# A change to a kernel

A Trainium2 kernel in raw Bass. Each change is traced through the code before it is run; then its result is given, and at the end why.

## The inputs

From the reference program:

~~~python
kernel_name = 'mk_xattn_ffn_d2_seqx_r8_f9e1e2'
~~~

The reference program's inputs, by name, type and shape:

~~~text
x: float32 [8, 128, 256]
ctx_2048: float32 [8, 128, 256]
L0_xattn_theta_w: float32 [64, 128]
L0_xattn_theta_b: float32 [64]
L0_xattn_phi_w: float32 [64, 128]
L0_xattn_phi_b: float32 [64]
L0_xattn_g_w: float32 [64, 128]
L0_xattn_g_b: float32 [64]
L0_xattn_ln_gamma: float32 [64, 256]
L0_xattn_ln_beta: float32 [64, 256]
L0_xattn_out_w: float32 [128, 64]
L0_xattn_out_b: float32 [128]
L0_ffn_w_gate: float32 [1024, 256]
L0_ffn_w_up: float32 [1024, 256]
L0_ffn_w_down: float32 [256, 1024]
L1_xattn_Wq: float32 [256, 256]
L1_xattn_bq: float32 [256]
L1_xattn_Wkv: float32 [256, 512]
L1_xattn_bkv: float32 [512]
L1_xattn_Wp: float32 [256, 256]
L1_xattn_bp: float32 [256]
L1_ffn_w1: float32 [1024, 256]
L1_ffn_b1: float32 [1024]
L1_ffn_gamma: float32 [1024]
L1_ffn_beta: float32 [1024]
L1_ffn_w2: float32 [256, 1024]
L1_ffn_b2: float32 [256]
~~~

## The kernel

This version passes the check below. Parts that the changes do not touch are left out, as marked.

~~~python
from contextlib import ExitStack
import numpy as np
import concourse.bass as bass
from concourse import mybir
ALU = mybir.AluOpType
ACT = mybir.ActivationFunctionType
AX = mybir.AxisListType
F32 = mybir.dt.float32
BF16 = mybir.dt.bfloat16
I16 = mybir.dt.int16
I32 = mybir.dt.int32
F16 = mybir.dt.float16
P = 128
T = 8
NP = T // 2
D = 256
F = 1024
FC = F // P
L = 64
H = 16
HD = D // H
NK = T * P
SLOT = 64
EPS = 1e-5
QMIN = 1e-8
# ... lines 26 to 46 stand in the diff
G_BANK = (1, 3, 7, 5)
K_BANK = (4, 3, 4, 3)
K_TR_BANK = (5, 5, 7, 5, 7, 5, 7, 5)
GATE_BANKS = (4, 5, 0, 1)
UP_BANKS = (6, 7, 2, 3)
ROWS = ["bq", "bk", "bp", "b2"]
WIDE_ROWS = ["b1", "gamma", "beta"]
def projected_at(u):
    t, r = divmod(u - PROJ_LAG, H)
    return t - 1 if r == 0 and 1 <= t < T else None
# ... lines 57 to 68 stand in the diff
    last = H + AV_LAG
    out = []
    for w in range(max(0, u - last), u):
        t, h = divmod(w, H)
        held = t >= 1 and h < 2 * AV_PAUSE
        if (H * t + AV_LAG + AV_PAUSE + h // 2 if held else w + AV_LAG) == u:
            out.append(w)
    return out
def build(nc, x, ctx_in, att_w, out_w, gam_bet, cols, ident, hada, blk, rows, wide_rows, w_gate, w_up, w_down,
          wq, wkv, wp, w1, w2, out):
    with ExitStack() as stack:
        def sb(name, shape, dt=F32):
            return stack.enter_context(nc.sbuf_tensor(name, shape, dt))
        def sem(name):
            return stack.enter_context(nc.semaphore(name))
# ... lines 84 to 93 left out
        idf = sb("idf", [P, P])
        idb = sb("idb", [P, P], BF16)
        idh = sb("idh", [P, P], F16)
# ... lines 97 to 105 left out
        stage = sb("stage", [P, 2, 2 * F])
        tern = sb("tern", [P, 5, 2 * F], BF16)
        wint = sb("wint", [P, 2 * F], I16)
# ... lines 109 to 121 left out
        kT = ra[:, 0:4096].bitcast(BF16).rearrange("p (j n) -> p j n", j=H // 2)
        qT = ra[:, 4096:8192].bitcast(BF16).rearrange("p (t j n) -> p t j n", t=T, j=H // 2)
        vq = ra[:, 8192:9216].bitcast(F16).rearrange("p (t n) -> p t n", t=T)
        rb = sb("rb", [P, 12 * 1024])
        ctxT = rb[:, 0:2048].rearrange("p (c n) -> p c n", c=2)
        vT = rb[:, 2048:4096].rearrange("p (c n) -> p c n", c=2)
        vi = rb[:, 4096:5120].bitcast(I16).rearrange("p (c n) -> p c n", c=2)
        vb = rb[:, 5120:6144].bitcast(BF16).rearrange("p (c n) -> p c n", c=2)
        kb = rb[:, 6144:6656]
        ki = rb[:, 6656:6912].bitcast(I16)
        kh = rb[:, 7168:7680]
        kr1 = rb[:, 7680:8192]
        k3 = [rb[:, 8192 + 1024 * b:9216 + 1024 * b].bitcast(BF16) for b in range(2)]
        thph = rb[:, 10240:12288].rearrange("p (j n) -> p j n", j=NP)
        inter = rb[:, 0:8192].rearrange("p (v c n) -> p v c n", v=2, c=FC)
# ... lines 137 to 144 stand in the diff
        oT = rb[:, 7168:7680].rearrange("p (b c n) -> p b c n", b=2, c=2)
        wide = rb[:, 4096:7168]
        rowv.update({n: wide[:, F * i:F * i + F] for i, n in enumerate(WIDE_ROWS)})
        hw = [ra[:, F * t:F * t + F] for t in range(T)]
        squares = rb[:, 0:512].bitcast(BF16)
        xq4 = stage[:, 0, 0:F].bitcast(BF16).rearrange("p (j n) -> p j n", j=NP)
        xqi = sb("xqi", [P, 2, 2 * D], I16)
        xqb = sb("xqb", [P, 2, 2 * D], BF16)
        xqT = sb("xqT", [P, 2, NK], BF16)
        sB = sb("sB", [P, NK])
        diag = sb("diag", [P, 2, P])
# ... lines 156 to 160 left out
        yi = sB[:, :].bitcast(I16).rearrange("p (b n) -> p b n", b=2)
# ... lines 162 to 168 left out
        ka = sb("ka", [P, 2 * H])
        ks = sb("ks", [P, 2 * H])
        kr = sb("kr", [P, 2 * H])
        sq = sb("sq", [P, T, H])
        va = sb("va", [P, 3, 2])
        nm = sb("nm", [P, 3])
        eb = sb("eb", [P, 3])
        es = sb("es", [P, 2, H])
        er = sb("er", [P, H])
        ps = stack.enter_context(nc.psum_tensor("ps", [P, 8 * 512], F32))
        def bank(b, n=1):
            return ps[:, b * 512:(b + n) * 512]
        def bank16(b):
# ... lines 182 to 187 stand in the diff
                                                    ("ld_att", "ld_const", "ld_row", "ld_kvw", "ld_qpw"))
        ld_wide, ld_ident = sem("ld_wide"), sem("ld_ident")
        ld_w = [sem(f"ld_w{i}") for i in range(5)]
        out_done = sem("out_done")
        const_set = sem("const_set")
        idb_set = sem("idb_set")
        xc_set = sem("xc_set")
        dve_link = sem("dve_link")
        pool_link = sem("pool_link")
        ln_stats, ln_rstd, ln_out = sem("ln_stats"), sem("ln_rstd"), sem("ln_out")
        w_abs, w_tot, w_scale, w_int, w_tern = (sem(n) for n in ("w_abs", "w_tot", "w_scale", "w_int", "w_tern"))
        a_thph, a_g, a_thph_sb, a_g_sb = sem("a_thph"), sem("a_g"), sem("a_thph_sb"), sem("a_g_sb")
        a_sc, a_max, a_exp, a_norm, a_pT, a_pT_act, a_pT_dve = (
            sem(n) for n in ("a_sc", "a_max", "a_exp", "a_norm", "a_pT", "a_pT_act", "a_pT_dve"))
        a_tx, a_tx_sb, a_mom, a_avg, a_var, a_rstd, a_h, a_w, a_x1 = (
            sem(n) for n in ("a_tx", "a_tx_sb", "a_mom", "a_avg", "a_var", "a_rstd", "a_h", "a_w", "a_x1"))
        c_t, c_t_sb, k_ps, k_hat, k_hi, k_three, k_tr, k_tr_sb = (
            sem(n) for n in ("c_t", "c_t_sb", "k_ps", "k_hat", "k_hi", "k_three", "k_tr", "k_tr_sb"))
        k_zero = sem("k_zero")
        v_ps, v_sb, v_q, v_tr, v_tr_sb = (sem(n) for n in ("v_ps", "v_sb", "v_q", "v_tr", "v_tr_sb"))
        tok_max, tok_inv, tok_int, xq_done, xq_tr, xq_tr_sb = (
            sem(n) for n in ("tok_max", "tok_inv", "tok_int", "xq_done", "xq_tr", "xq_tr_sb"))
        d_diag, sb_ps, sb_done = sem("d_diag"), sem("sb_ps"), sem("sb_done")
        gu_ps, g_scaled, g_silu, gu_out, mix_sum, mix_dif = (
            sem(n) for n in ("gu_ps", "g_scaled", "g_silu", "gu_out", "mix_sum", "mix_dif"))
        y_ps, y_scale, y_int, y_bf, y_tr, y_tr_sb, dn_ps, x2_done = (
            sem(n) for n in ("y_ps", "y_scale", "y_int", "y_bf", "y_tr", "y_tr_sb", "dn_ps", "x2_done"))
        q_pad = [sem(f"q_pad{b}") for b in range(2)]
        qz_zero = sem("qz_zero")
# ... lines 217 to 224 stand in the diff
            sem(n) for n in ("f_ps", "f_h", "f_gelu", "f_mean", "f_sq", "f_rstd", "f_norm", "f_gamma", "f_scale",
                             "f_int", "f_bf", "f_tr", "f_tr_sb", "f_dn", "f_out", "x3b"))
        f_sd = sem("f_sd")
        wp_set = sem("wp_set")
        x_d = x.rearrange("b p d -> p b d")
        c_d = ctx_in.rearrange("b p d -> p b d")
        o_d = out.rearrange("b p d -> p b d")
        w_d = [w_gate, w_up, w_down, w1, w2]
        GATE, UP, DOWN, W1, W2 = range(5)
        def tokens(n):
            return xqb[:, n % 2, :] if n < NP else xq4[:, n - NP, :]
# ... lines 236 to 240 left out
        def wslot(i):
            return stage[:, i % 2, :]
# ... lines 243 to 246 left out
        def _(sp):
            sp.dma_start(attw[:, :], att_w).then_inc(ld_att, 16)
            for j in range(NP):
                sp.dma_start(pair(xs, j), pair(x_d, j)).then_inc(ld_x[j], 16)
                sp.dma_start(pair(cx, j), pair(c_d, j)).then_inc(ld_c[j], 16)
            sp.dma_start(wkvs[:, :, :], wkv).then_inc(ld_kvw, 16)
            for i in range(2):
                sp.dma_start(wslot(i), w_d[i]).then_inc(ld_w[i], 16)
            sp.dma_start(wqs[:, :, :], wq).then_inc(ld_qpw, 16)
            sp.dma_start(wps[:, :, :], wp).then_inc(ld_qpw, 16)
            for i in range(2, 5):
# ... lines 258 to 273 stand in the diff
            sp.wait_ge(out_done, 16 * T)
        @block.gpsimd
        def _(pool):
            link_n = [0]
            def link(ins):
                link_n[0] += 1
                ins.then_inc(pool_link, 1)
                pool.wait_ge(pool_link, link_n[0])
            def rsqrt(src, tmp, dst, n, done):
                link(nc.gpsimd.tensor_scalar(tmp, src, EPS, 1.0, ALU.add, ALU.mult))
                nc.gpsimd.tensor_tensor(dst, tmp, mhalf[:, 0:n], ALU.pow).then_inc(done, 1)
# ... lines 285 to 291 left out
            pool.dma_start(row[:, :], rows.to_broadcast([P, row.shape[1]])).then_inc(ld_row, 16)
# ... lines 293 to 301 left out
            def k_parts(j):
                v = k3[j % 2].rearrange("p (a s d) -> p a s d", s=4, d=HD)
                pool.wait_ge(k_hi, j + 1)
                h3 = kh.rearrange("p (a d) -> p a d", d=HD)
                r3 = kr1.rearrange("p (a d) -> p a d", d=HD)
# ... lines 307 to 309 left out
            for b in range(2):
                v = k3[b].rearrange("p (a s d) -> p a s d", s=4, d=HD)
# ... lines 312 to 333 left out
                    nc.gpsimd.tensor_tensor(dst[:, :, 1], src[:, :, 0], src[:, :, 1], ALU.subtract).then_inc(mix_dif, 1)
            nc.gpsimd.memset(rb[:, 0:2048], 0.0).then_inc(qz_zero, 1)
            def x2_bp(j):
                pool.wait_ge(x2_done, 2 * j + 2)
                pool.wait_ge(ld_row, 16)
                nc.gpsimd.tensor_tensor(pair(x1, j), pair(x2, j),
                                        rowv["bp"].unsqueeze(1).to_broadcast([P, 2, D]), ALU.add).then_inc(x2b, 1)
            for j in range(NP):
                ln(2, j)
                if j < NP - 1:
                    x2_bp(j)
# ... lines 345 to 355 stand in the diff
                    x3_b2(projected_at(u - 3))
                tl = projected_at(u - 2)
                if tl is not None and tl % 2 == 1:
                    ln(3, tl // 2)
            def f_minus_mean(t):
                pool.wait_ge(f_gelu, t + 1)
                nc.gpsimd.tensor_scalar(fneg[:, t:t + 1], fsum[:, t:t + 1], -1.0 / F, None, ALU.mult).then_inc(f_mean, 1)
            def f_gammas(t):
                pool.wait_ge(f_norm, t + 1)
                pool.wait_ge(ld_wide, 16)
                nc.gpsimd.tensor_tensor(hw[t], hw[t], rowv["gamma"], ALU.mult).then_inc(f_gamma, 1)
# ... lines 367 to 383 left out
        def _(act):
            A = nc.scalar.activation
            act.dma_start(idf[:, :], ident).then_inc(ld_ident, 16)
# ... lines 387 to 392 left out
            nc.scalar.activation(idb[:, :], idf[:, :], ACT.Copy)
            nc.scalar.activation(idh[:, :], idf[:, :], ACT.Copy).then_inc(idb_set, 1)
            def thph_out(j):
# ... lines 396 to 398 left out
                A(thph[:, j, 0:D], b[:, 0:D], ACT.Identity, bias=col[:, 0:1])
                A(thph[:, j, D:2 * D], b[:, D:2 * D], ACT.Identity, bias=col[:, 1:2]).then_inc(a_thph_sb, 1)
            def exps(j):
# ... lines 402 to 404 left out
                for i in range(4):
                    ins = A(prob[:, j % 2, D * i:D * i + D], bank(PAIR_BANK[j], 2)[:, D * i:D * i + D], ACT.Exp,
                            bias=nmax[:, j, i:i + 1], accum_out=psm[:, j, i:i + 1])
                ins.then_inc(a_exp, 1)
            def pT_out(j):
# ... lines 410 to 412 left out
                A(probT[:, j % 2, 0:512], bank(PAIR_BANK[j]), ACT.Copy).then_inc(a_pT_act, 1)
            def tx_out(j):
                act.wait_ge(a_tx, j + 1)
                A(tx[:, j, :], bank(PAIR_BANK[j])[:, 0:D], ACT.Identity,
                  bias=col[:, 2:3]).then_inc(a_tx_sb, 1)
            def w_sums(i):
                act.wait_ge(ld_w[i], 16)
                A(tern[:, i, :], wslot(i), ACT.Abs, accum_out=wsum[:, i:i + 1]).then_inc(w_abs, 1)
            def w_round(i):
# ... lines 422 to 424 left out
                A(wint[:, :], wslot(i), ACT.Identity, scale=wrec[:, i:i + 1]).then_inc(w_int, 1)
            def ctxT_out(j):
                act.wait_ge(c_t, j + 1)
                A(ctxT[:, :, D * j:D * j + D], bank(4 + j % 2).rearrange("p (c n) -> p c n", c=2),
                  ACT.Copy).then_inc(c_t_sb, 1)
            def k_high(j):
# ... lines 431 to 434 left out
                v = k3[j % 2].rearrange("p (a s d) -> p a s d", s=4, d=HD)
                A(v[:, :, 0, :], kh.rearrange("p (a d) -> p a d", d=HD), ACT.Copy).then_inc(k_hi, 1)
            def kT_out(t):
                act.wait_ge(k_tr, t + 1)
                A(kT[:, :, P * t:P * t + P], bank16(K_TR_BANK[t]).rearrange("p (j n) -> p j n", j=H // 2),
                  ACT.Copy).then_inc(k_tr_sb, 1)
            def vT_out(c):
                act.wait_ge(v_ps, c + 1)
                A(vT[:, c, :], bank(4, 2), ACT.Identity, bias=col[:, 4 + c:5 + c]).then_inc(v_sb, 1)
# ... lines 444 to 482 left out
            def sB_out(j):
                act.wait_ge(sb_ps, j + 1)
                A(sB[:, D * j:D * j + D], bank(j % 2)[:, 0:D], ACT.Identity,
                  scale=wmean[:, GATE:GATE + 1]).then_inc(sb_done, 1)
            def silu(n):
# ... lines 488 to 490 left out
                A(sl[:, n % 2, :], gs[:, n % 2, :], ACT.Silu).then_inc(g_silu, 1)
            def y_round(t):
# ... lines 493 to 495 left out
                A(yi[:, t % 2, :], bank(2 * (t % 2), 2), ACT.Identity, scale=yqs[:, t:t + 1]).then_inc(y_int, 1)
# ... lines 497 to 507 left out
            def n_out(j):
                act.wait_ge(n_tr, j + 1)
                A(xn3T[:, :, D * j:D * j + D], bank(6).rearrange("p (c n) -> p c n", c=2),
                  ACT.Copy).then_inc(n_tr_sb, 1)
            def q_copies(j):
# ... lines 513 to 515 left out
                A(q4[j % 2].rearrange("p (a s d) -> p a s d", s=4, d=HD),
                  ki.rearrange("p (a d) -> p a d", d=HD).unsqueeze(2).to_broadcast([P, 2 * H, 4, HD]),
                  ACT.Copy).then_inc(q_four, 1)
            def yT_out(t):
                act.wait_ge(y_tr, t + 1)
                if t >= 2:
                    act.wait_ge(dn_ps, t - 1)
                A(yT[:, t % 2, :], bank16(4), ACT.Copy).then_inc(y_tr_sb, 1)
            def qT_out(t):
                act.wait_ge(q_tr, t + 1)
                A(qT[:, t, :, :], bank16(6).rearrange("p (j n) -> p j n", j=H // 2),
                  ACT.Copy).then_inc(q_tr_sb, 1)
            def o_out(t):
# ... lines 529 to 553 stand in the diff
                    o_out(tp)
            for t in range(T + 1):
                if t < T:
                    y_round(t)
                if t >= 1:
                    yT_out(t - 1)
                if t in N_TR:
                    n_out(N_TR[t])
                if t in Q_TR:
                    qT_out(Q_TR[t])
                if t in Q_PROJ and t < T:
                    q_copies(Q_PROJ[t])
            n_out(2)
            q_copies(1)
            qT_out(2)
            qT_out(3)
            q_copies(2)
            n_out(3)
            attention(0)
            qT_out(4)
            qT_out(5)
            q_copies(3)
            attention(1)
# ... lines 577 to 584 stand in the diff
                act.wait_ge(f_h, t + 1)
                A(hw[t], hw[t], ACT.Gelu, accum_out=fsum[:, t:t + 1]).then_inc(f_gelu, 1)
            def f_squares(t):
                act.wait_ge(f_mean, t + 1)
                if t >= 1:
                    act.wait_ge(f_sq, t)
                A(squares, hw[t], ACT.Square, bias=fneg[:, t:t + 1], accum_out=fsq[:, t:t + 1]).then_inc(f_sq, 1)
            def f_normalise(t):
                act.wait_ge(f_rstd, t + 1)
                A(hw[t], hw[t], ACT.Identity, bias=fnrs[:, t:t + 1], scale=frs[:, t:t + 1]).then_inc(f_norm, 1)
            def f_round(t):
# ... lines 596 to 598 left out
                A(yi[:, t % 2, :], hw[t], ACT.Identity, scale=yrc[:, t:t + 1]).then_inc(f_int, 1)
# ... lines 600 to 614 left out
        def _(dve):
# ... lines 616 to 681 left out
            def quantise_rows(psum, bias, factor, scale, out_i):
                link(V.tensor_tensor(kb.rearrange("p (b n) -> p b n", b=2), psum.rearrange("p (b n) -> p b n", b=2),
                                     bias.unsqueeze(1).to_broadcast([P, 2, D]), ALU.add))
                kb3 = kb.rearrange("p (a d) -> p a d", d=HD)
                link(V.tensor_reduce(ka[:, :], kb3, AX.X, ALU.max, apply_absolute_value=True))
                link(V.tensor_scalar(scale, ka[:, :], factor / 127.0, QMIN, ALU.mult, ALU.max))
                link(V.reciprocal(kr[:, :], scale))
                if factor != 1.0:
                    link(V.tensor_scalar(kr[:, :], kr[:, :], factor, None, ALU.mult))
                return V.tensor_tensor(out_i.rearrange("p (a d) -> p a d", d=HD), kb3,
                                       kr[:, :].unsqueeze(2).to_broadcast([P, 2 * H, HD]), ALU.mult)
            def k_quant(j):
# ... lines 694 to 698 left out
                V.tensor_tensor(kh.rearrange("p (a d) -> p a d", d=HD), ki.rearrange("p (a d) -> p a d", d=HD),
                                ks[:, :].unsqueeze(2).to_broadcast([P, 2 * H, HD]), ALU.mult).then_inc(k_hat, 1)
# ... lines 701 to 707 left out
            def v_out(c):
                dve.wait_ge(v_tr, c + 1)
                V.tensor_copy(vq[:, :, P * c:P * c + P],
                              bank16(5).rearrange("p (t n) -> p t n", t=T)).then_inc(v_tr_sb, 1)
# ... lines 712 to 715 left out
            def w_clip(i):
                dve.wait_ge(w_int, i + 1)
                V.tensor_scalar(tern[:, i, :], wint[:, :], 1.0, -1.0, ALU.min, ALU.max).then_inc(w_tern, 1)
# ... lines 719 to 736 left out
            def token_clip(n):
                dve.wait_ge(tok_int, n + 1)
                if 2 <= n < NP:
                    dve.wait_ge(xq_tr, n - 1)
# ... lines 741 to 746 left out
            def xqT_out(j, n, b):
                dve.wait_ge(xq_tr, n + 1)
                V.tensor_copy(xqT[:, :, D * j:D * j + D], b.rearrange("p (c n) -> p c n", c=2)).then_inc(xq_tr_sb, 1)
            def token_scales(j):
# ... lines 751 to 756 left out
                for i in range(2):
                    ins = V.tensor_scalar(diag[:, i, :], idf[:, :], sd[:, 2 * j + i:2 * j + i + 1], None, ALU.mult)
# ... lines 759 to 822 left out
            xqT_out(0, 0, bank16(6)[:, 0:512])
# ... lines 824 to 826 left out
            xqT_out(1, 1, bank16(6)[:, 0:512])
# ... lines 828 to 831 left out
            xqT_out(2, 2, bank16(6)[:, 0:512])
# ... lines 833 to 836 left out
            xqT_out(3, 3, bank16(6)[:, 0:512])
            token_scales(3)
            w_scales(3)
            def g_scale(n):
                hf, c = divmod(n, FC)
# ... lines 842 to 847 left out
            def gu_product(n):
                hf, c = divmod(n, FC)
# ... lines 850 to 892 left out
            def q_quant4(j):
                dve.wait_ge(q_ps, j + 1)
                if j >= 1:
                    dve.wait_ge(q_four, j)
                quantise_rows(bank(7), rowv["bq"], 0.25, sq[:, 2 * j:2 * j + 2, :].rearrange("p t h -> p (t h)"),
                              ki).then_inc(q_int, 1)
            def scale_wp():
                dve.wait_ge(ld_qpw, 32)
                for k in range(2):
                    ins = V.tensor_scalar(wps[:, k, :], wps[:, k, :], va[:, 1, k:k + 1], FP16_UNIT, ALU.mult, ALU.mult)
                ins.then_inc(wp_set, 1)
            def o_sums(t):
                dve.wait_ge(s_exp, H * t + H)
                if t >= 1:
                    dve.wait_ge(o_norm, t)
                V.reciprocal(er[:, :], es[:, t % 2, :]).then_inc(o_inv, 1)
            def o_scale(t):
# ... lines 910 to 926 stand in the diff
                                ALU.mult).then_inc(f_sd, 1)
            def attention(u):
                if u < U:
                    dve.wait_ge(s_ps, u + 1)
                    if u >= 3:
# ... lines 932 to 940 stand in the diff
                    o_sums((u - SUM_LAG) // H - 1)
                if projected_at(u) is not None:
                    o_residual(projected_at(u))
                for step in range(2, 9):
                    tl = projected_at(u - step)
                    if tl is None or tl % 2 == 0:
                        continue
                    j = tl // 2
                    if step == 2:
                        dve.wait_ge(x3_done, tl + 1)
                        ln_statistics(3, j, x3)
# ... lines 952 to 978 left out
                if t in Q_PROJ:
                    q_quant4(Q_PROJ[t])
                if t == 1:
                    scale_wp()
            y_residual(7)
            x2_statistics(3)
            q_quant4(2)
            ln_apply(2, 3, x2)
            attention(0)
            attention(1)
            q_quant4(3)
# ... lines 990 to 997 stand in the diff
                dve.wait_ge(f_sd, t // 2 + 1)
                V.scalar_tensor_tensor(out=hw[t], in0=bank(WIDE_BANK[t % 2], 2), scalar=sd[:, t:t + 1],
                                       in1=rowv["b1"], op0=ALU.mult, op1=ALU.add).then_inc(f_h, 1)
            def f_scales(t):
                dve.wait_ge(f_gamma, t + 1)
                link(V.tensor_tensor(hw[t], hw[t], rowv["beta"], ALU.add))
                c = slice(t, t + 1)
                link(V.tensor_reduce(ymx[:, c], hw[t], AX.X, ALU.max, apply_absolute_value=True))
                link(V.tensor_scalar(ycl[:, c], ymx[:, c], EPS, None, ALU.max))
                link(V.reciprocal(nmr[:, c], ycl[:, c]))
                V.tensor_scalar(fac[:, c], ycl[:, c], wmean[:, W2:W2 + 1], 1.0 / 127.0, ALU.mult, ALU.mult)
# ... lines 1009 to 1014 left out
            def fT_out(t):
                dve.wait_ge(f_tr, t + 1)
                if t >= 2:
                    dve.wait_ge(f_dn, t - 1)
                V.tensor_copy(yT[:, t % 2, :], bank16(t % 2)).then_inc(f_tr_sb, 1)
            def f_residual(t):
                dve.wait_ge(f_dn, t + 1)
                dve.wait_ge(x3b, t + 1)
                V.scalar_tensor_tensor(out=xn[:, t, :], in0=bank(6 + t % 2)[:, 0:D],
                                       scalar=fac[:, t:t + 1], in1=x1[:, t, :], op0=ALU.mult,
                                       op1=ALU.add).then_inc(f_out, 1)
            f_bias(0)
            for t in range(T + 5):
                if 2 <= t < T:
                    f_bias(t)
# ... lines 1030 to 1036 stand in the diff
                if t == 1:
                    ln_apply(3, NP - 1, x3)
# ... lines 1039 to 1045 stand in the diff
                    f_to_bf(t - 3)
                if 4 <= t < T + 4:
                    fT_out(t - 4)
                if t >= 5:
                    f_residual(t - 5)
        @block.tensor
        def _(pe):
            M = nc.tensor.matmul
            TR = nc.tensor.transpose
            def project(j):
                if j == 0:
# ... lines 1057 to 1062 left out
                for i in range(2):
                    M(b[L * i:L * i + L, 0:D], attw[:, 0:L], cx[:, 2 * j + i, :], start=True, stop=True)
                for i in range(2):
                    ins = M(b[L * i:L * i + L, D:2 * D], attw[:, L:2 * L], xn[:, 2 * j + i, :], start=True, stop=True)
                ins.then_inc(a_thph, 1)
            def values1(j):
# ... lines 1069 to 1071 left out
                for i in range(2):
                    for s in range(2):
                        o = (2 * i + s) * L
                        ins = M(g[:, o:o + L], xn[:, 2 * j + i, P * s:P * s + P], attw[:, 2 * L:3 * L],
                                start=True, stop=True)
                ins.then_inc(a_g, 1)
            def scores1(j):
# ... lines 1079 to 1083 left out
                for i in range(2):
                    r = slice(L * i, L * i + L)
                    for s in range(2):
                        o = (2 * i + s) * D
                        ins = M(b[:, o:o + D], thph[r, j, P * s:P * s + P], thph[r, j, D:2 * D], start=True, stop=True)
                ins.then_inc(a_sc, 1)
            def prob_transposes(j):
                pe.wait_ge(a_norm, j + 1)
                b = bank(PAIR_BANK[j], 2)
                for i in range(2):
                    for s in range(2):
                        for c in range(2):
                            o = (2 * i + s) * D + P * c
                            ins = TR(b[:, o:o + P], prob[:, j % 2, (2 * i + c) * D + P * s:(2 * i + c) * D + P * s + P],
                                     idf[:, :])
                ins.then_inc(a_pT, 1)
            def attend1(j):
# ... lines 1101 to 1104 left out
                for i in range(2):
                    for s in range(2):
                        ins = M(b[L * i:L * i + L, :], gsb[:, j, (2 * i + s) * L:(2 * i + s) * L + L],
                                probT[:, j % 2, (2 * i + s) * D:(2 * i + s) * D + D], start=(s == 0), stop=(s == 1))
                ins.then_inc(a_tx, 1)
            def average(j):
                pe.wait_ge(a_mom, j + 1)
                pe.wait_ge(ld_const, 80)
                M(bank(PAIR_BANK[j] + 1)[:, 0:2], half_mean[:, :], mvt[:, j, :], start=True,
                  stop=True).then_inc(a_avg, 1)
            def project_out(j):
                pe.wait_ge(a_h, j + 1)
                for i in range(2):
                    r = slice(L * i, L * i + L)
                    ins = M(bank(PAIR_BANK[j] + i)[:, 0:D], outw[r, :], hh[r, j, :], start=True, stop=True)
                ins.then_inc(a_w, 1)
            def token_transposes(j, n, b):
                pe.wait_ge(xq_done, n + 1)
                if 1 <= n < NP:
                    pe.wait_ge(xq_tr_sb, n)
                for c in range(2):
                    for i in range(2):
                        ins = TR(b[:, D * c + P * i:D * c + P * i + P], tokens(n)[:, D * i + P * c:D * i + P * c + P],
                                 idb[:, :])
                ins.then_inc(xq_tr, 1)
            def gate_scale(j):
# ... lines 1131 to 1135 left out
                for i in range(2):
                    ins = M(bank(j % 2)[:, P * i:P * i + P], ones[:, :], diag[:, i, :], start=True, stop=True)
                ins.then_inc(sb_ps, 1)
            def ctx_transposes(j):
# ... lines 1140 to 1143 left out
                for c in range(2):
                    for i in range(2):
                        ins = TR(bank(4 + j % 2)[:, D * c + P * i:D * c + P * i + P], cx[:, 2 * j + i, P * c:P * c + P],
                                 idf[:, :])
                ins.then_inc(c_t, 1)
            def v_project(c):
# ... lines 1150 to 1156 left out
                for hf in range(2):
                    for k in range(2):
                        ins = M(bank(4 + hf), wkvs[:, k, D + P * c:D + P * c + P],
                                ctxT[:, k, 512 * hf:512 * hf + 512], start=(k == 0), stop=(k == 1))
                ins.then_inc(v_ps, 1)
            def v_transposes(c):
# ... lines 1163 to 1167 left out
                for t in range(T):
                    ins = TR(bank16(5)[:, P * t:P * t + P], vb[:, c, P * t:P * t + P], idb[:, :])
                ins.then_inc(v_tr, 1)
            def k_project(j):
                if j == 0:
                    pe.wait_ge(v_sb, 2)
                elif j == 1:
# ... lines 1175 to 1177 left out
                for i in range(2):
                    t = 2 * j + i
                    for k in range(2):
                        ins = M(bank(K_BANK[j])[:, D * i:D * i + D], ctxT[:, k, P * t:P * t + P], wkvs[:, k, 0:D],
                                start=(k == 0), stop=(k == 1))
                ins.then_inc(k_ps, 1)
            def head_transposes(t, src, b, ready, freed, freed_at, done):
# ... lines 1185 to 1188 left out
                for jj in range(H // 2):
                    o = (t % 2) * 1024 + jj * P
                    ins = TR(b[:, jj * P:jj * P + P], src[:, o:o + P], idb[:, :])
                ins.then_inc(done, 1)
            def k_transposes(j):
                for t in (2 * j, 2 * j + 1):
# ... lines 1195 to 1198 left out
                    head_transposes(t, k3[j % 2], bank16(K_TR_BANK[t]), k_three, k_tr_sb, t if t < 3 else t - 1, k_tr)
            def w_total(i):
# ... lines 1201 to 1206 left out
                M(bank(2)[:, i:i + 1], ones[:, :], wsum[:, i:i + 1], start=True, stop=True).then_inc(w_tot, 1)
# ... lines 1208 to 1248 left out
            token_transposes(0, 0, bank16(6)[:, 0:512])
            k_project(3)
            average(3)
            token_transposes(1, 1, bank16(6)[:, 0:512])
# ... lines 1253 to 1255 left out
            token_transposes(2, 2, bank16(6)[:, 0:512])
# ... lines 1257 to 1260 left out
            token_transposes(3, 3, bank16(6)[:, 0:512])
            gate_scale(2)
            gate_scale(3)
            def gate_up(n):
                hf, c = divmod(n, FC)
# ... lines 1266 to 1272 left out
                for w, b in ((GATE, GATE_BANKS), (UP, UP_BANKS)):
                    for k in range(2):
                        ins = M(bank(b[n % 4]), tern[:, w, F * k + P * c:F * k + P * c + P],
                                xqT[:, k, 512 * hf:512 * hf + 512], start=(k == 0), stop=(k == 1))
                ins.then_inc(gu_ps, 1)
            def hadamard(t):
# ... lines 1279 to 1284 left out
                for c in range(FC):
                    ins = M(bank(2 * (t % 2), 2)[:, P * c:P * c + P], mixes[hf][:, c, P * (t % 4):P * (t % 4) + P],
                            h128[:, :], start=True, stop=True)
                ins.then_inc(y_ps, 1)
            def wide_transposes(t, ready, freed, ring, b, done):
# ... lines 1290 to 1292 left out
                for c in range(FC):
                    ins = TR(b[:, P * c:P * c + P], yb[:, t % 2, P * c:P * c + P], idb[:, :])
                ins.then_inc(done, 1)
            def down(t, w, ready, freed, ring, b, done):
# ... lines 1297 to 1299 left out
                for c in range(FC):
                    ins = M(b, yT[:, t % 2, P * c:P * c + P], tern[:, w, D * c:D * c + D], start=(c == 0),
# ... lines 1302 to 1317 left out
            def n_transposes(j):
                pe.wait_ge(ln_out, 2 * NP + j + 1)
                bank_6_read()
                for c in range(2):
                    for i in range(2):
                        ins = TR(bank(6)[:, D * c + P * i:D * c + P * i + P], xn[:, 2 * j + i, P * c:P * c + P],
                                 idf[:, :])
                ins.then_inc(n_tr, 1)
                in_bank_6[0] += 1
            def q_project(j):
# ... lines 1328 to 1331 left out
                for i in range(2):
                    t = 2 * j + i
                    for k in range(2):
                        ins = M(bank(7)[:, D * i:D * i + D], xn3T[:, k, P * t:P * t + P], wqs[:, k, :],
                                start=(k == 0), stop=(k == 1))
                ins.then_inc(q_ps, 1)
            def q_transposes(t):
                bank_6_read()
                head_transposes(t, q4[(t // 2) % 2], bank16(6), q_four, None, 0, q_tr)
                in_bank_6[1] += 1
            def scores(u):
                t, h = divmod(u, H)
                if h == 0:
                    pe.wait_ge(q_pad[t % 2], 32 * (t // 2 + 1))
                if u < 2:
                    pe.wait_ge(y_int, T - 1 + u)
                if u == 2:
                    pe.wait_ge(y_tr_sb, T)
                    pe.wait_ge(x2_done, T)
                if u >= 3:
                    pe.wait_ge(s_exp, u - 2)
                for hf in range(2):
# ... lines 1354 to 1384 stand in the diff
                    pe.wait_ge(o_tr_sb, t + 1)
                ins = M(bank(7)[:, D:2 * D], oT[:, t % 2, k, :], wps[:, k, :], start=(k == 0), stop=(k == 1))
                if k == 1:
                    ins.then_inc(p_ps, 1)
            def widen(t):
                pe.wait_ge(xq_tr_sb, NP + t // 2 + 1)
                if t >= 2:
                    pe.wait_ge(f_h, t - 1)
                for hf in range(2):
                    for k in range(2):
                        ins = M(bank(WIDE_BANK[t % 2] + hf), xqT[:, k, P * t:P * t + P],
                                tern[:, W1, F * k + 512 * hf:F * k + 512 * hf + 512], start=(k == 0), stop=(k == 1))
                ins.then_inc(f_ps, 1)
            for t in range(T + 1):
# ... lines 1399 to 1402 left out
                if t >= 1:
                    if t == 1:
                        pe.wait_ge(w_tern, 3)
                    wide_transposes(t - 1, y_bf, y_tr_sb, 1, bank16(4), y_tr)
# ... lines 1407 to 1415 left out
            q_transposes(2)
            q_transposes(3)
            for u in range(FIRST):
                scores(u)
            n_transposes(3)
            q_project(3)
            q_transposes(4)
            q_transposes(5)
            scores(3)
            q_transposes(6)
            q_transposes(7)
            scores(4)
# ... lines 1428 to 1440 stand in the diff
                if boundary_at(u, O_TR_LAG) is not None:
                    o_transposes(boundary_at(u, O_TR_LAG))
                for k in range(2):
                    if boundary_at(u, O_PROJ_LAG + k) is not None:
# ... lines 1445 to 1459 stand in the diff
            for t in range(2, T + 5):
# ... lines 1461 to 1467 stand in the diff
                    pe.wait_ge(xq_tr_sb, 2 * NP)
                if t >= 5:
                    down(t - 5, W2, f_tr_sb, f_out, 2, bank(6 + (t - 5) % 2)[:, 0:D], f_dn)
def kernel(**inputs):
    import concourse.bacc as bacc
    from concourse.bass_utils import run_bass_kernel_spmd
    a = {k: np.ascontiguousarray(v) for k, v in inputs.items()}
    f32 = np.float32
    def chunks(w, n):
        return np.ascontiguousarray(w.reshape(n, P, -1).transpose(1, 0, 2))
    def twice(v):
# ... lines 1479 to 1485 left out
    arrays = {
# ... lines 1487 to 1496 left out
        "wide_rows": np.concatenate([a[row_of[n]] for n in WIDE_ROWS])[None, :],
# ... lines 1498 to 1506 left out
    args = [nc.dram_tensor(k, v.shape, mybir.dt.from_np(v.dtype), kind="ExternalInput").ap() for k, v in arrays.items()]
# ... lines 1508 to 1511 left out
~~~

## The check

Each version is built for the chip and then run in the instruction-level simulator with its race detector on. The run must end, and the outputs must be finite and agree with the reference within bounds. A version can fail by a data race, a semaphore race, a deadlock, NaN or inf, wrong values, a read of memory that it has not written, or a refusal by the build. The simulator fills memory that was never written with NaN and refuses most reads of bytes that still belong to an earlier tile.

## Change 1, to the kernel above

~~~diff
--- before.py
+++ after.py
@@ -26,21 +26,23 @@
 LN255 = float(np.log(255.0))
 FP16_UNIT = 2.0 ** 24
 U = T * H
-MOVE_LAG = 1
+MOVE_LAG = 2
 TR_LAG = 3
-AV_LAG = 4
-O_LAG = 4
-AV_PAUSE = 4
-RINGS = 6
+AV_LAG = 7
+O_LAG = 7
+AV_PAUSE = 2
+E_RING = 8
+R_RING = 10
+ON_TENSOR = (1, 4, 12, 15)
 N_STAT, N_APPLY, N_TR, Q_PROJ = {3: 0, 5: 1, 7: 2}, {4: 0, 6: 1, 8: 2}, {5: 0, 7: 1}, {6: 0, 8: 1}
 Q_TR = {7: 0, 8: 1}
 FIRST = 3
 SUM_LAG = 3
-PROJ_LAG = 7
-O_OUT_LAG = 3
-O_TR_LAG = 5
-O_PROJ_LAG = 6
-TOKEN_BANKS = (0, 1, 6, 7)
+PROJ_LAG = 14
+O_OUT_LAG = 8
+O_TR_LAG = 9
+O_PROJ_LAG = 12
+TOKEN_BANKS = (0, 1, 0, 7)
 WIDE_BANK = (4, 2)
 PAIR_BANK = (0, 2, 6, 0)
 THPH_BANK = (0, 2, 6, 4)
@@ -57,12 +59,12 @@
 def boundary_at(u, lag):
     t, r = divmod(u - lag, H)
     return t - 1 if r == 0 and 1 <= t < T else None
-def by_vector(w):
-    return w % 3 == 2
-def moved_by_vector(w):
-    return sum(by_vector(i) for i in range(w + 1))
-def moved_by_scalar(w):
-    return w + 1 - moved_by_vector(w)
+def by_tensor(w):
+    return w % H in ON_TENSOR
+def turned_by_tensor(w):
+    return sum(by_tensor(i) for i in range(w + 1))
+def turned_by_dma(w):
+    return sum(not by_tensor(i) for i in range(w % R_RING, w + 1, R_RING))
 def attended_at(u):
     if u >= U:
         return [u - AV_LAG]
@@ -137,8 +139,9 @@
         mixed = rb[:, 8192:12288].rearrange("p (c n) -> p c n", c=FC)
         mixes = [ra[:, 4096:8192].rearrange("p (c n) -> p c n", c=FC), mixed]
         xn3T = rb[:, 2048:4096].rearrange("p (c n) -> p c n", c=2)
-        esc = [rb[:, 8192 + 512 * b:8704 + 512 * b].bitcast(I16) for b in range(3)]
-        rT = [tern[:, b // 2, 1024 * (b % 2):1024 * (b % 2) + 1024].bitcast(F16) for b in range(RINGS)]
+        esc = [rb[:, 8192 + 512 * b:8704 + 512 * b].bitcast(I16) for b in range(E_RING)]
+        rT = [tern[:, b // 2, 1024 * (b % 2):1024 * (b % 2) + 1024].bitcast(F16) for b in range(6)]
+        rT += [stage[:, 1, 512 * b:512 * b + 512].bitcast(F16) for b in range(R_RING - 6)]
         q4 = [rb[:, 4096 + 1024 * b:5120 + 1024 * b].bitcast(BF16) for b in range(2)]
         qz = [rb[:, 1024 * b:1024 * b + 1024].bitcast(BF16).rearrange("p (j e n) -> p j e n", e=2, n=P) for b in range(2)]
         osb = rb[:, 2048:4096].rearrange("p (t n) -> p t n", t=T)
@@ -182,6 +185,8 @@
             return bank(b).bitcast(BF16)
         def half_bank(b):
             return bank(b).bitcast(F16)
+        def token_bank(j):
+            return bank16(TOKEN_BANKS[j])[:, 512 * (j == 2):512 * (j == 2) + 512]
         ld_x = [sem(f"ld_x{j}") for j in range(NP)]
         ld_c = [sem(f"ld_c{j}") for j in range(NP)]
         ld_att, ld_const, ld_row, ld_kvw, ld_qpw = (sem(n) for n in
@@ -217,8 +222,9 @@
         n_tr, n_tr_sb, q_ps, q_four, q_tr, q_tr_sb = (
             sem(n) for n in ("n_tr", "n_tr_sb", "q_ps", "q_four", "q_tr", "q_tr_sb"))
         q_int = sem("q_int")
-        s_ps, s_max, s_bias, s_exp, s_tr, s_moved_act, s_moved_dve, s_av = (
-            sem(n) for n in ("s_ps", "s_max", "s_bias", "s_exp", "s_tr", "s_moved_act", "s_moved_dve", "s_av"))
+        s_ps, s_max, s_bias, s_exp, s_tr, s_moved, s_av = (
+            sem(n) for n in ("s_ps", "s_max", "s_bias", "s_exp", "s_tr", "s_moved", "s_av"))
+        s_turned = [sem(f"s_turned{b}") for b in range(R_RING)]
         o_inv, o_norm, o_tr, o_tr_sb, p_ps, x3_done, x2b = (
             sem(n) for n in ("o_inv", "o_norm", "o_tr", "o_tr_sb", "p_ps", "x3_done", "x2b"))
         f_ps, f_h, f_gelu, f_mean, f_sq, f_rstd, f_norm, f_gamma, f_scale, f_int, f_bf, f_tr, f_tr_sb, f_dn, f_out, x3b = (
@@ -258,16 +264,29 @@
                 sp.wait_ge(w_int, i - 1)
                 sp.dma_start(wslot(i), w_d[i]).then_inc(ld_w[i], 16)
             sp.wait_ge(qz_zero, 1)
-            for t in range(T):
-                if t == T // 2:
-                    sp.wait_ge(q_four, NP)
-                    sp.dma_start(wide, wide_rows.to_broadcast([P, wide.shape[1]])).then_inc(ld_wide, 16)
+            def pad_queries(t):
                 sp.wait_ge(q_tr_sb, t + 1)
                 if t >= 2:
                     sp.wait_ge(s_ps, H * (t - 1))
                 for e in range(2):
                     r = slice(SLOT * e, SLOT * e + SLOT)
                     sp.dma_start(qz[t % 2][r, :, e, :], qT[r, t, :, :]).then_inc(q_pad[t % 2], 16)
+            def turn(u):
+                sp.wait_ge(s_exp, u + 1)
+                if u >= R_RING:
+                    sp.wait_ge(s_av, u - R_RING + 1)
+                sp.dma_start_transpose(rT[u % R_RING].rearrange("p (c n) -> p c n", c=T),
+                                       esc[u % E_RING].bitcast(F16)).then_inc(s_turned[u % R_RING], 16)
+            pad_queries(0)
+            pad_queries(1)
+            for u in range(U):
+                if not by_tensor(u):
+                    turn(u)
+                if u == H // 2:
+                    sp.wait_ge(q_four, NP)
+                    sp.dma_start(wide, wide_rows.to_broadcast([P, wide.shape[1]])).then_inc(ld_wide, 16)
+                if u % H == 1 and 2 <= u // H + 1 < T:
+                    pad_queries(u // H + 1)
             for t in range(T):
                 sp.wait_ge(f_out, t + 1)
                 sp.dma_start(o_d[:, t, :], xn[:, t, :]).then_inc(out_done, 16)
@@ -345,11 +364,14 @@
             def x3_b2(t):
                 pool.wait_ge(x3_done, t + 1)
                 nc.gpsimd.tensor_tensor(x1[:, t, :], x3[:, t, :], rowv["b2"], ALU.add).then_inc(x3b, 1)
-            for u in range(U):
+            def bias(u):
                 t, h = divmod(u, H)
                 pool.wait_ge(s_max, u + 1)
                 nc.gpsimd.tensor_scalar(eb[:, u % 3:u % 3 + 1], nm[:, u % 3:u % 3 + 1], sq[:, t, h:h + 1],
                                         LN255, ALU.mult, ALU.add).then_inc(s_bias, 1)
+            for u in range(U + 3):
+                if u < U:
+                    bias(u)
                 if u == H:
                     x2_bp(NP - 1)
                 if projected_at(u - 3) is not None:
@@ -529,25 +551,28 @@
                 act.wait_ge(o_tr, t + 1)
                 if t >= 2:
                     act.wait_ge(p_ps, t - 1)
-                A(oT[:, t % 2, :, :], bank(7)[:, D:2 * D].rearrange("p (c n) -> p c n", c=2),
+                A(oT[:, t % 2, :, :], bank(7)[:, 0:D].rearrange("p (c n) -> p c n", c=2),
                   ACT.Copy).then_inc(o_tr_sb, 1)
             def move(w):
-                act.wait_ge(s_tr, w + 1)
-                if w >= RINGS:
-                    act.wait_ge(s_av, w - RINGS + 1)
-                A(rT[w % RINGS].bitcast(I32), bank(6).bitcast(I32), ACT.Copy).then_inc(s_moved_act, 1)
+                act.wait_ge(s_tr, turned_by_tensor(w))
+                if w >= R_RING:
+                    act.wait_ge(s_av, w - R_RING + 1)
+                A(rT[w % R_RING].bitcast(I32), bank(7).bitcast(I32), ACT.Copy).then_inc(s_moved, 1)
             def attention(u):
                 if u < U:
                     t, h = divmod(u, H)
                     act.wait_ge(s_bias, u + 1)
-                    if u >= 3:
-                        act.wait_ge(s_tr, u - 2)
+                    v = u - E_RING
+                    if v >= 0 and by_tensor(v):
+                        act.wait_ge(s_tr, turned_by_tensor(v))
+                    elif v >= 0:
+                        act.wait_ge(s_turned[v % R_RING], 16 * turned_by_dma(v))
                     if h == 0 and t >= 2:
                         act.wait_ge(o_norm, t - 1)
-                    A(esc[u % 3], bank(2 * (u % 3), 2), ACT.Exp, bias=eb[:, u % 3:u % 3 + 1], scale=sq[:, t, h:h + 1],
+                    A(esc[u % E_RING], bank(2 * (u % 3), 2), ACT.Exp, bias=eb[:, u % 3:u % 3 + 1], scale=sq[:, t, h:h + 1],
                       accum_out=es[:, t % 2, h:h + 1]).then_inc(s_exp, 1)
                 w = u - MOVE_LAG
-                if u >= FIRST and w < U and not by_vector(w):
+                if 0 <= w < U and by_tensor(w):
                     move(w)
                 tp = boundary_at(u, O_OUT_LAG)
                 if tp is not None:
@@ -577,8 +602,6 @@
             qT_out(6)
             attention(2)
             qT_out(7)
-            move(0)
-            move(1)
             for u in range(FIRST, U + MOVE_LAG):
                 attention(u)
             def gelu(t):
@@ -910,17 +933,12 @@
                 dve.wait_ge(s_av, H * t + H)
                 dve.wait_ge(o_inv, t + 1)
                 V.tensor_tensor(osb[:, t, :].rearrange("p (h d) -> p h d", h=H),
-                                bank(7)[:, 0:D].rearrange("p (h d) -> p h d", h=H),
+                                bank(6)[:, 0:D].rearrange("p (h d) -> p h d", h=H),
                                 er[:, :].unsqueeze(2).to_broadcast([P, H, HD]), ALU.mult).then_inc(o_norm, 1)
             def o_residual(t):
                 dve.wait_ge(p_ps, t + 1)
                 dve.wait_ge(x2b, t // 2 + 1)
                 V.tensor_tensor(x3[:, t, :], bank(7)[:, D:2 * D], x1[:, t, :], ALU.add).then_inc(x3_done, 1)
-            def move(w):
-                dve.wait_ge(s_tr, w + 1)
-                if w >= RINGS:
-                    dve.wait_ge(s_av, w - RINGS + 1)
-                V.tensor_copy(rT[w % RINGS].bitcast(F32), bank(6)).then_inc(s_moved_dve, 1)
             def token_scale(j):
                 tj = slice(2 * j, 2 * j + 2)
                 V.tensor_scalar(sd[:, tj], am[:, tj], wmean[:, W1:W1 + 1], 1.0 / 127.0, ALU.mult,
@@ -932,9 +950,6 @@
                         dve.wait_ge(s_bias, u - 2)
                     V.tensor_reduce(nm[:, u % 3:u % 3 + 1], bank(2 * (u % 3), 2), AX.X, ALU.max,
                                     negate=True).then_inc(s_max, 1)
-                w = u - TR_LAG
-                if 0 <= w < U and by_vector(w):
-                    move(w)
                 if u >= H + O_LAG and (u - O_LAG) % H == 0:
                     o_scale((u - O_LAG) // H - 1)
                 if u >= H + SUM_LAG and (u - SUM_LAG) % H == 0:
@@ -990,8 +1005,8 @@
             attention(2)
             for u in range(FIRST, U + O_LAG):
                 attention(u)
-            for j in (0, 1):
-                xqT_out(j, NP + j, bank16(TOKEN_BANKS[j])[:, 0:512])
+            for j in range(NP - 1):
+                xqT_out(j, NP + j, token_bank(j))
             dve.wait_ge(ld_wide, 16)
             def f_bias(t):
                 dve.wait_ge(f_ps, t + 1)
@@ -1030,7 +1045,6 @@
                 if t == 0:
                     f_bias(1)
                     o_scale(T - 1)
-                    xqT_out(2, NP + 2, bank16(TOKEN_BANKS[2])[:, 0:512])
                     o_residual(T - 1)
                     dve.wait_ge(x3_done, T)
                     ln_statistics(3, NP - 1, x3)
@@ -1039,7 +1053,7 @@
                     quantise_tokens(NP - 1, 127.0, 2 * NP - 1)
                     token_scale(NP - 1)
                 if t == 3:
-                    xqT_out(NP - 1, 2 * NP - 1, bank16(TOKEN_BANKS[NP - 1])[:, 0:512])
+                    xqT_out(NP - 1, 2 * NP - 1, token_bank(NP - 1))
                 if 2 <= t < T + 2:
                     f_scales(t - 2)
                 if 3 <= t < T + 3:
@@ -1354,31 +1368,34 @@
                     ins = M(bank(2 * (u % 3) + hf), qz[t % 2][:, h // 2, h % 2, :], kT[:, h // 2, 512 * hf:512 * hf + 512],
                             start=True, stop=True)
                 ins.then_inc(s_ps, 1)
-            def moved(u):
-                if by_vector(u):
-                    pe.wait_ge(s_moved_dve, moved_by_vector(u))
-                else:
-                    pe.wait_ge(s_moved_act, moved_by_scalar(u))
             def round_transposes(u):
+                t, h = divmod(u, H)
                 pe.wait_ge(s_exp, u + 1)
-                if u >= 1:
-                    moved(u - 1)
+                if t >= 1 and h + TR_LAG > O_TR_LAG:
+                    pe.wait_ge(x3_done, t)
+                if turned_by_tensor(u) >= 2:
+                    pe.wait_ge(s_moved, turned_by_tensor(u) - 1)
                 for c in range(T):
-                    ins = TR(half_bank(6)[:, P * c:P * c + P], esc[u % 3].bitcast(F16)[:, P * c:P * c + P], idh[:, :])
+                    ins = TR(half_bank(7)[:, P * c:P * c + P], esc[u % E_RING].bitcast(F16)[:, P * c:P * c + P],
+                             idh[:, :])
                 ins.then_inc(s_tr, 1)
             def attend(u):
                 t, h = divmod(u, H)
-                moved(u)
+                if by_tensor(u):
+                    pe.wait_ge(s_moved, turned_by_tensor(u))
+                else:
+                    pe.wait_ge(s_turned[u % R_RING], 16 * turned_by_dma(u))
                 if h == 0 and t >= 1:
-                    pe.wait_ge(x3_done, t)
+                    pe.wait_ge(o_norm, t)
                 for c in range(T):
-                    ins = M(bank(7)[:, HD * h:HD * h + HD], rT[u % RINGS][:, P * c:P * c + P],
+                    ins = M(bank(6)[:, HD * h:HD * h + HD], rT[u % R_RING][:, P * c:P * c + P],
                             vq[:, c, HD * h:HD * h + HD], start=(c == 0), stop=(c == T - 1))
                 ins.then_inc(s_av, 1)
             def o_transposes(t):
                 pe.wait_ge(o_norm, t + 1)
+                pe.wait_ge(s_moved, turned_by_tensor(min(H * (t + 1) + O_TR_LAG - TR_LAG, U - 1)))
                 for c in range(2):
-                    ins = TR(bank(7)[:, D + P * c:D + P * c + P], osb[:, t, P * c:P * c + P], idf[:, :])
+                    ins = TR(bank(7)[:, P * c:P * c + P], osb[:, t, P * c:P * c + P], idf[:, :])
                 ins.then_inc(o_tr, 1)
             def o_project(t, k):
                 if k == 0:
@@ -1428,13 +1445,13 @@
             pe.wait_ge(q_tr_sb, T)
             pe.wait_ge(q_four, NP)
             pe.wait_ge(wp_set, 1)
-            round_transposes(0)
-            round_transposes(1)
-            attend(0)
-            for u in range(TR_LAG + 2, U + AV_LAG):
+            for w in range(FIRST + 2 - TR_LAG):
+                if by_tensor(w):
+                    round_transposes(w)
+            for u in range(FIRST + 2, U + AV_LAG):
                 if u < U:
                     scores(u)
-                if u - TR_LAG < U:
+                if u - TR_LAG < U and by_tensor(u - TR_LAG):
                     round_transposes(u - TR_LAG)
                 for w in attended_at(u):
                     attend(w)
@@ -1445,15 +1462,14 @@
                         o_project(boundary_at(u, O_PROJ_LAG + k), k)
                 if u == U + 1:
                     pe.wait_ge(s_exp, U - 1)
-                    for j in (0, 1):
-                        token_transposes(j, NP + j, bank16(TOKEN_BANKS[j])[:, 0:512])
+                    for j in range(NP - 1):
+                        token_transposes(j, NP + j, token_bank(j))
                 if u == U + 2:
                     pe.wait_ge(w_tern, 5)
                     widen(0)
                 if u == U + 3:
                     pe.wait_ge(s_exp, U)
                     widen(1)
-            token_transposes(2, NP + 2, bank16(TOKEN_BANKS[2])[:, 0:512])
             o_transposes(T - 1)
             o_project(T - 1, 0)
             o_project(T - 1, 1)
@@ -1461,7 +1477,7 @@
                 if t < T:
                     widen(t)
                 if t == 3:
-                    token_transposes(NP - 1, 2 * NP - 1, bank16(TOKEN_BANKS[NP - 1])[:, 0:512])
+                    token_transposes(NP - 1, 2 * NP - 1, token_bank(NP - 1))
                 if 4 <= t < T + 4:
                     wide_transposes(t - 4, f_bf, f_tr_sb, 2, bank16(t % 2), f_tr)
                 if t == 5:
~~~

### Trace

1. Hunks in order.
- Constants: MOVE_LAG 2, AV_LAG/O_LAG 7, AV_PAUSE 2, E_RING 8, R_RING 10, ON_TENSOR, PROJ_LAG 14, O_OUT/O_TR/O_PROJ lags 8/9/12, TOKEN_BANKS (0,1,0,7).
- Helpers: `by_tensor`, `turned_by_tensor`, `turned_by_dma`.
- Buffers: eight `esc`, ten `rT` (four in `stage[:,1]`), `token_bank`.
- Semaphores: `s_moved` and ten `s_turned` replace the two moved counters.
- Sync: `pad_queries`, `turn` (DMA transpose), the wide load at u=8.
- Pool: loop extended to U+3.
- Scalar: o_out reads bank 7 0:D; moves; waits for `esc` slots.
- Vector: o_scale reads bank 6, moves are dropped, three xqT_out follow the loop.
- Tensor: transposes in bank 7, attend in bank 6, three token transposes at u=U+1.

2. Space. `esc[7]` ends at 8192+4096=12288, exactly the size of `rb`. It overlaps `mixed`, read by hadamard(4..7). Scalar runs y_round(7), after y_ps, before any exp, so those reads are over. `rT[9]` ends at 2048 of `stage[:,1,:]`, which has 2F=2048 words. Each slot has 1024 fp16. Semaphores stay below the 256 on the core, of which some are reserved.

3. Can `rT` overwrite live weights? turn(0) writes tern[0] after s_exp>=1, hence after scores(0), which follows the gate/up matmuls. turn(5) writes tern[2] after scores(5), and scores(2) waited on x2_done T, so `down` is finished. turn(6) writes stage[1] after exp(6); the printed Scalar sequence from the y loop on has no w_round, so W1's round must come earlier. Its call sits in omitted lines, as do any other aliases of stage[1].

4. Is the DMA transpose legal? It is issued from SP, on 2-byte data, 128 rows by 1024 columns, with SBUF as destination. The Trainium skill's DMA page requires HWDGE, a 2-byte dtype, a partition count that is a multiple of 16, and one transposing stream at a time. All turns are on SP. Output [p,c,n] matches the eight per-block TR results that attend expects.

5. Slot counts. u=0: s_turned[0] reaches 16, attend(0) waits 16. u=10: s_av>=1, then 32. u=20: slot 0, h=4, by tensor, uses s_moved instead. turned_by_dma(30) counts 0,10,30 = 3, so 48. Each later turn of a slot waits for the attend that consumed the previous contents, so no two DMAs in flight share a semaphore. exp(8) waits s_turned[0]>=16; exp(9) waits s_tr>=1 for v=1. The last tensor turn, 127, is number 32.

6. Attend order. For t=1, h=0,1 fall at u=25, h=2,3 at 26, h=4 at 27; h=15 of tile 0 falls at 22. At u=128 w=121, and at 134 w=127. The order is monotone, so the s_av counts hold.

7. Does SP stall scores? After turn(17) it pads tile 2, needing s_ps>=16 and q_tr_sb>=3; scores(32) comes later. Tile 7 is padded after u=97. The wide load at u=8 overwrites q4, but turn(8) required s_exp>=9 and scores(8) follows q_transposes(7). Both uses are ordered.

8. Bank 7 for a middle tile, relative to 16t: transposes h=1,4 at 4 and 7, moved by Scalar at 3 and 6. o_transposes at 9 waits for `turned_by_tensor(16t+6)`, covering both moves. o_project runs at 12 and 13; the tensor turns there would be h=9,10, neither in ON_TENSOR, so no `start` or transpose splits the accumulation. h=12 is transposed at 15 and waits x3_done>=t, produced by Vector at 14. Scalar's move(12) at 14 waits for that transpose, while scores(16t+15) needs only exp(16t+12). No cycle.

9. Bank 6: PE waits q_tr_sb T before its loop; h=0 of each later tile waits o_norm>=t, after o_scale read the bank at lag 7. For the last tile, o_sums(7) is at 131, inside range(135), and o_scale(7) follows separately. Pool reaches x3_b2(6) at u=129, which U+3 covers.

10. Late tokens. TOKEN_BANKS puts j=0 in bank 0 columns 0:512 and j=2 in bank 0 columns 512:1024 of bf16; j=1 is in bank 1. PE issues all three back to back after s_exp>=127, and exp(126) has indeed released banks 0 and 1. The three outputs do not overlap in bytes.

11. Does anything keep Vector's read of j=0 away from PE's write of j=2? `xqT_out(0, 4, ...)` waits xq_tr>=5, met as soon as token_transposes(0) completes. The guard `if 1 <= n < NP: pe.wait_ge(xq_tr_sb, n)` skips n=6, leaving only xq_done>=7. Vector's last wait before it is s_exp>=128 in o_sums(7), and exp(127) depends only on scores(127), earlier than the token transposes. So neither direction is ordered: PE may write bank 0 while Vector reads it, in the same partitions. The PSUM page of the Trainium skill says TensorE write and VectorE read of one bank and quadrant collide even on disjoint columns, and asks for semaphores by bank. Earlier, tokens 0..3 sharing bank 6 did have the xq_tr_sb guard, and the old late banks were all different.

12. Likely timing: PE's twelve transposes start near the end of exp(126), while Vector waits for exp(127), roughly a microsecond more. The overlap may never occur in simulated time, and a detector working on bytes alone would see disjoint ranges.

13. widen(0) at U+2 waits xq_tr_sb>=5; Vector's tail needs nothing later from PE, so it proceeds. widen(1) at U+3 has s_exp>=128. `hw[0]` covers kT only after the last scores; vq at 8192 is untouched.

14. Weighing: rings, counts, bank 7 and the hand-overs close. The one open place is bank 0 at the tail, shared by token_transposes(2) and xqT_out(0) with no semaphore between them. It depends on schedule and on judging by bank, so the forecast is a bank conflict, with a pass nearly as likely.

Verdict before the run: it fails with a data race (chance of passing: 46 in 100).

### Result

The version failed with a data race.

~~~text
PsumBankConflict: PSUM bank conflict (core 0): DVE READ(ps) and the earlier PE WRITE(ps) both use PSUM bank 0, partitions 0-31, and nothing orders them: the earlier instruction is PE instruction #2137 and engine DVE is only synchronized with PE instructions through #2129.
Prior Instruction I-5930 :  PE Matmult out=[dt.bfloat16@ps_set+896:[[8192, 128], [1, 128]]] in=[dt.bfloat16@idb_set:[[128, 128], [1, 128]], dt.bfloat16@stage_set+1408:[[8192, 128], [1, 128]]] start_tensor_calc=True stop_tensor_calc=True is_transpose=True tile_size=(128, 128) tile_position=(0, 0)  update:S[xq_tr]++1
Current Instruction I-2988 : DVE TensorCopy wait:S[xq_tr]>=5 out=[dt.bfloat16@xqT_set:[[2048, 128], [1024, 2], [1, 256]]] in=[dt.bfloat16@ps_set:[[8192, 128], [1, 512]]]  update:S[xq_tr_sb]++1
  Fil
~~~

## Trying a fix

Step 11 found it. PE #2137 is `token_transposes(2, NP + 2, ...)`, whose bfloat16 columns 896 on lie in bank 0. The DVE TensorCopy is `xqT_out(0, ...)`, ordered by `xq_tr>=5` only through #2129. PE must wait for that read, `xq_tr_sb` 5.

~~~diff
--- before.py
+++ after.py
@@ -1137,4 +1137,6 @@
                 if 1 <= n < NP:
                     pe.wait_ge(xq_tr_sb, n)
+                if n == NP + 2:
+                    pe.wait_ge(xq_tr_sb, NP + 1)
                 for c in range(2):
                     for i in range(2):
~~~

Token 6 now enters bank 0 only after Vector's fifth `xqT_out` has read it. A deadlock is the new risk: Vector reaches that read after `o_sums(7)`, which needs exp(127) and so `scores(127)`, already issued; `attend(123)` and the last round transposes are not needed for it. `widen(0)` waits for the same count soon after. The tail past this message is less tested, but its hand-overs of banks 0, 6 and 7 appear ordered. Chance of passing: 84 in 100.

The patched version passed the check.

The patched version passed the check; it was not run on a chip. The patch cures the fault: group 6's write to bank 0 now follows Vector's read of group 4. It gives up issuing the three token groups back to back, and with PE in order the work behind group 6 waits too; the shared bank and the new rings stay.

## Why change 1 failed

The deciding rule is on the Trainium skill's PSUM page: a TensorE write and a VectorE read of one bank and quadrant at once raise `PSUM_COLLISION`, disjoint columns included. Before the change the late groups 4, 5 and 6 used banks 0, 1 and 6, so no read of one shared a bank with another's write. A chip would be harmed whenever the two overlap in time.

The trace in hindsight. The forecast was right; steps 10 and 11 decided it. Two details of step 11 are inexact: in `o_sums(7)` the wait for `o_norm` >= 7 follows the one for `s_exp` >= 128, though Vector raises `o_norm` itself, and exp(127) also waits for `s_bias` and `s_turned`, neither of which depends on the late token groups. Its conclusion stands. Step 7 has a false detail: `by_tensor(17)` is true, so SP issues no `turn(17)`, and it pads tile 2 after `turn(16)`; the waits of `pad_queries(2)` that the step names are right, and the verdict does not rest on this. The result settles step 12's doubt: the checker judged by bank and ordering, not by bytes or simulated overlap. Step 12's timing estimate was a guess, and step 14's near-even weighing leaned on it. Step 3 rested on left-out lines for the last use of `stage[:, 1]`; the patched version, which differs only by the added wait, supports that those uses are ordered in the simulator.

To carry over. When a change puts two tiles into different columns of one PSUM bank in the same 32-partition quadrants, check that every access to the first by one engine is ordered against every access to the second by another engine; disjoint bytes do not separate them.
